# Key-value product accumulation moved to the TAILS bank, with chunk slots released by the tensor engine

A Trainium2 kernel in raw Bass, reviewed for correctness before it was run.

## The reference

~~~python
import numpy as np
import jax
import jax.numpy as jnp
def _softmax(x, axis=-1):
    return jax.nn.softmax(x, axis=axis)
def _gelu(x):
    return jax.nn.gelu(x, approximate=True)
def _silu(x):
    return jax.nn.silu(x)
def _sigmoid(x):
    return jax.nn.sigmoid(x)
def _layernorm(x, axis=-1, eps=1e-05):
    m = jnp.mean(x, axis=axis, keepdims=True)
    v = jnp.var(x, axis=axis, keepdims=True)
    return (x - m) / jnp.sqrt(v + eps)
def _scatter_add(tgt, idx, src, axis=0):
    return tgt.at[idx].add(src)
def _segment_sum(src, seg, n):
    return jax.ops.segment_sum(src, seg, n)
kernel_name = 'mk_gps_d1_gnn_r8_956198'
def setup_inputs(seed: int=0):
    np.random.seed(seed)
    _w = jnp.asarray
    def _rec_inputs():
        import jax
        import jax.numpy as jnp
        _gk = jax.random.key(seed)
        x = -0.0001126 + 1 * jax.random.normal(jax.random.fold_in(_gk, 1), (3750, 256), jnp.float32)
        src = jax.random.randint(jax.random.fold_in(_gk, 2), (120000,), 0, 3750, jnp.int32)
        dst = jnp.minimum((3750 * jax.random.uniform(jax.random.fold_in(_gk, 3), (120000,)) ** 2.0).astype(jnp.int32), 29999)
        _o = jnp.argsort(dst, stable=True)
        src = src[_o]
        dst = dst[_o]
        edge_type_8 = jax.random.randint(jax.random.fold_in(_gk, 12), (120000,), 0, 8, jnp.int32)
        return (x, src, dst, edge_type_8)
    x, src, dst, edge_type_8 = _rec_inputs()
    def _L0_gnn_setup():
        import jax, jax.numpy as jnp
        import numpy as np
        N_NODES = 3750
        N_EDGES = 60000
        IN_FEAT = 256
        OUT_FEAT = 256
        N_RELS = 8
        N_HEADS = 4
        HEAD_DIM = OUT_FEAT // N_HEADS
        LEAKY_SLOPE = 0.2
        key = jax.random.key(seed)
        ks = jax.random.split(key, 8)
        inputs = jax.random.normal(ks[0], (N_NODES, IN_FEAT), dtype=jnp.float32)
        conv_weights = jax.random.normal(ks[1], (N_RELS, N_HEADS, IN_FEAT, HEAD_DIM), dtype=jnp.float32) * (1.0 / np.sqrt(IN_FEAT))
        attn_l = jax.random.normal(ks[2], (N_RELS, N_HEADS, HEAD_DIM), dtype=jnp.float32) * 0.1
        attn_r = jax.random.normal(ks[3], (N_RELS, N_HEADS, HEAD_DIM), dtype=jnp.float32) * 0.1
        h_bias = jax.random.normal(ks[4], (OUT_FEAT,), dtype=jnp.float32) * 0.02
        edge_src = jax.random.randint(ks[5], (N_EDGES,), 0, N_NODES, dtype=jnp.int32)
        edge_dst = jax.random.randint(ks[6], (N_EDGES,), 0, N_NODES, dtype=jnp.int32)
        edge_type = jax.random.randint(ks[7], (N_EDGES,), 0, N_RELS, dtype=jnp.int32)
        return {'inputs': inputs, 'conv_weights': conv_weights, 'attn_l': attn_l, 'attn_r': attn_r, 'h_bias': h_bias, 'edge_src': edge_src, 'edge_dst': edge_dst, 'edge_type': edge_type}
    _L0_gnn_all = _L0_gnn_setup()
    _L0_gnn_in = {k: v for k, v in _L0_gnn_all.items() if k in ('conv_weights', 'attn_l', 'attn_r', 'h_bias')}
    del _L0_gnn_all
    def _L0_mix_setup():
        import jax, jax.numpy as jnp
        import numpy as np
        HEADS = 8
        DIM_HEAD = 64
        EPS = 1e-05
        def _inst_norm(t):
            mu = jnp.mean(t, axis=-1, keepdims=True)
            var = jnp.var(t, axis=-1, keepdims=True)
            return (t - mu) / jnp.sqrt(var + EPS)
        key = jax.random.key(seed)
        k1, k2, k3, k4 = jax.random.split(key, 4)
        b, n, dim = (4, 1024, 256)
        inner = HEADS * DIM_HEAD
        x = jax.random.normal(k1, (b, n, dim), dtype=jnp.float32)
        w_qkv = jax.random.normal(k2, (dim, 3 * inner), dtype=jnp.float32) * (1.0 / DIM_HEAD)
        w_out = jax.random.normal(k3, (inner, dim), dtype=jnp.float32) * dim ** (-0.5)
        b_out = jax.random.normal(k4, (dim,), dtype=jnp.float32) * 0.01
        return {'x': x, 'w_qkv': w_qkv, 'w_out': w_out, 'b_out': b_out}
    _L0_mix_all = _L0_mix_setup()
    _L0_mix_in = {k: v for k, v in _L0_mix_all.items() if k in ('w_qkv', 'w_out', 'b_out')}
    del _L0_mix_all
    def _L0_ffn_setup():
        import jax, jax.numpy as jnp
        import numpy as np
        B, S, D = (8, 512, 256)
        H = 4 * D
        CAPACITY = 0.5
        key = jax.random.key(seed)
        ks = jax.random.split(key, 6)
        x = jax.random.normal(ks[0], (B, S, D), dtype=jnp.float32)
        attention_mask = jnp.zeros((B, 1, 1, S), dtype=jnp.float32)
        wr = jax.random.normal(ks[1], (D, 1), dtype=jnp.float32) * 0.02
        br = jnp.zeros((1,), dtype=jnp.float32)
        w1 = jax.random.normal(ks[2], (D, H), dtype=jnp.float32) * 0.02
        b1 = jnp.zeros((H,), dtype=jnp.float32)
        w2 = jax.random.normal(ks[3], (H, D), dtype=jnp.float32) * 0.02
        b2 = jnp.zeros((D,), dtype=jnp.float32)
        return {'x': x, 'attention_mask': attention_mask, 'wr': wr, 'br': br, 'w1': w1, 'b1': b1, 'w2': w2, 'b2': b2}
    _L0_ffn_all = _L0_ffn_setup()
    _L0_ffn_in = {k: v for k, v in _L0_ffn_all.items() if k in ('attention_mask', 'wr', 'br', 'w1', 'b1', 'w2', 'b2')}
    del _L0_ffn_all
    return {'x': x, 'src': src, 'dst': dst, 'edge_type_8': edge_type_8, 'L0_gnn_conv_weights': _L0_gnn_in['conv_weights'], 'L0_gnn_attn_l': _L0_gnn_in['attn_l'], 'L0_gnn_attn_r': _L0_gnn_in['attn_r'], 'L0_gnn_h_bias': _L0_gnn_in['h_bias'], 'L0_mix_w_qkv': _L0_mix_in['w_qkv'], 'L0_mix_w_out': _L0_mix_in['w_out'], 'L0_mix_b_out': _L0_mix_in['b_out'], 'L0_ffn_attention_mask': _L0_ffn_in['attention_mask'], 'L0_ffn_wr': _L0_ffn_in['wr'], 'L0_ffn_br': _L0_ffn_in['br'], 'L0_ffn_w1': _L0_ffn_in['w1'], 'L0_ffn_b1': _L0_ffn_in['b1'], 'L0_ffn_w2': _L0_ffn_in['w2'], 'L0_ffn_b2': _L0_ffn_in['b2']}
def reference(x, src, dst, edge_type_8, L0_gnn_conv_weights, L0_gnn_attn_l, L0_gnn_attn_r, L0_gnn_h_bias, L0_mix_w_qkv, L0_mix_w_out, L0_mix_b_out, L0_ffn_attention_mask, L0_ffn_wr, L0_ffn_br, L0_ffn_w1, L0_ffn_b1, L0_ffn_w2, L0_ffn_b2):
    import jax
    import jax.numpy as jnp
    def _L0_gnn_ref(inputs, conv_weights, attn_l, attn_r, h_bias, edge_src, edge_dst, edge_type):
        import jax, jax.numpy as jnp
        import numpy as np
        N_NODES = 3750
        N_EDGES = 60000
        IN_FEAT = 256
        OUT_FEAT = 256
        N_RELS = 8
        N_HEADS = 4
        HEAD_DIM = OUT_FEAT // N_HEADS
        LEAKY_SLOPE = 0.2
        feat_all = jnp.einsum('ni,rhid->rnhd', inputs, conv_weights)
        feat_src_e = feat_all[edge_type, edge_src]
        feat_dst_e = feat_all[edge_type, edge_dst]
        el = jnp.sum(feat_src_e * attn_l[edge_type], axis=-1)
        er = jnp.sum(feat_dst_e * attn_r[edge_type], axis=-1)
        e = jax.nn.leaky_relu(el + er, negative_slope=LEAKY_SLOPE)
        m = jax.ops.segment_max(e, edge_dst, num_segments=N_NODES)
        ex = jnp.exp(e - m[edge_dst])
        denom = jax.ops.segment_sum(ex, edge_dst, num_segments=N_NODES)
        alpha = ex / denom[edge_dst]
        h = jax.ops.segment_sum(alpha[..., None] * feat_src_e, edge_dst, num_segments=N_NODES)
        h = h.reshape(N_NODES, OUT_FEAT) + h_bias
        return h
    def _L0_mix_ref(x, w_qkv, w_out, b_out):
        import jax, jax.numpy as jnp
        import numpy as np
        HEADS = 8
        DIM_HEAD = 64
        EPS = 1e-05
        def _inst_norm(t):
            mu = jnp.mean(t, axis=-1, keepdims=True)
            var = jnp.var(t, axis=-1, keepdims=True)
            return (t - mu) / jnp.sqrt(var + EPS)
        b, n, dim = x.shape
        qkv = x @ w_qkv
        q, k, v = jnp.split(qkv, 3, axis=-1)
        to_heads = lambda t: t.reshape(b, n, HEADS, DIM_HEAD).transpose(0, 2, 1, 3)
        q, k, v = (to_heads(q), to_heads(k), to_heads(v))
        k = _inst_norm(k)
        v = _inst_norm(v)
        dots = jnp.einsum('bhnd,bhne->bhde', k, v)
        out = jnp.einsum('bhnd,bhde->bhne', q, dots) * (1.0 / n)
        out = out.transpose(0, 2, 1, 3).reshape(b, n, HEADS * DIM_HEAD)
        return out @ w_out + b_out
    def _L0_ffn_ref(x, attention_mask, wr, br, w1, b1, w2, b2):
        import jax, jax.numpy as jnp
        import numpy as np
        B, S, D = (8, 512, 256)
        H = 4 * D
        CAPACITY = 0.5
        b, s, d = x.shape
        weights = (jnp.einsum('bsd,do->bso', x, wr) + br)[..., 0]
        k = max(1, int(CAPACITY * s))
        kk = k - 1 if k > 1 else 1
        _, idx = jax.lax.top_k(weights, k)
        sel_idx = idx[:, :kk]
        sel = jnp.take_along_axis(x, sel_idx[:, :, None], axis=1)
        h = jax.nn.gelu(jnp.einsum('bkd,dh->bkh', sel, w1) + b1)
        y = jnp.einsum('bkh,hd->bkd', h, w2) + b2
        w_sel = jnp.take_along_axis(weights, sel_idx, axis=1)
        y = y * w_sel[..., None]
        batch_idx = jnp.arange(b)[:, None]
        processed = jnp.zeros_like(x).at[batch_idx, sel_idx].set(y)
        return processed + x
    xn = _layernorm(x, axis=-1)
    x = x + _L0_gnn_ref(xn, L0_gnn_conv_weights, L0_gnn_attn_l, L0_gnn_attn_r, L0_gnn_h_bias, src, dst, edge_type_8) + _L0_mix_ref(xn[None], L0_mix_w_qkv, L0_mix_w_out, L0_mix_b_out)[0]
    x = x + _L0_ffn_ref(_layernorm(x, axis=-1)[None], L0_ffn_attention_mask, L0_ffn_wr, L0_ffn_br, L0_ffn_w1, L0_ffn_b1, L0_ffn_w2, L0_ffn_b2)[0]
    return x
_drawn_inputs = setup_inputs
def setup_inputs(seed=0):
    import zlib
    import numpy as np
    out = dict(_drawn_inputs(seed))
    spreads = {'L0_ffn_b1': (0.0, 0.8), 'L0_ffn_b2': (0.0, 0.691)}
    factors = {'L0_gnn_h_bias': 3.075,
     'L0_mix_b_out': 6.54,
     'L0_ffn_wr': 3.806,
     'L0_ffn_w1': 4.348,
     'L0_ffn_w2': 4.061}
    for name, (base, spread) in spreads.items():
        noise = np.random.default_rng([zlib.crc32(name.encode()), seed]).standard_normal(out[name].shape)
        drawn = base * np.exp(spread * noise) if base else spread * noise
        out[name] = jnp.asarray(drawn.astype(out[name].dtype))
    for name, factor in factors.items():
        out[name] = (out[name] * factor).astype(out[name].dtype)
    return out
~~~

## The kernel before

This version passed the check below.

Parts that the change does not touch are left out, as marked.

~~~python
import concourse.bass as bass
from concourse import mybir
from contextlib import ExitStack
NODES, DIM = 3750, 256
P = 128
NODE_TILES = -(-NODES // P)
NODES_PAD = NODE_TILES * P
RELS, HEADS, HEAD_DIM = 8, 4, 64
HEAD_COLS = HEAD_DIM + 1
ROW = HEADS * HEAD_COLS
EDGES = 120000
CHUNK_COLS = 15
SLOTS = 3
CHUNK_EDGES = P * CHUNK_COLS
CHUNKS = -(-EDGES // CHUNK_EDGES)
EDGES_PAD = CHUNKS * CHUNK_EDGES
CE = CHUNK_COLS * HEADS
MIX_HEADS, MIX_DIM = 8, 64
INNER = MIX_HEADS * MIX_DIM
HIDDEN = 4 * DIM
HID_TILES = HIDDEN // P
SELECTED = NODES // 2 - 1
GROUP_TILES = 3
GROUPS = NODE_TILES // GROUP_TILES
GROUP_TOKENS = GROUP_TILES * P
ITERS = CHUNKS // SLOTS
KV_ITERS = NODE_TILES // 2
MIX_ITERS = ITERS - KV_ITERS
MIX_TILES = NODE_TILES // MIX_ITERS
SEARCH_ROW = 504
SEARCH_ROWS = EDGES_PAD // SEARCH_ROW
PART_EDGES = EDGES_PAD // P
PIECE = 105
PIECES = PART_EDGES // PIECE
EPS = 1e-5
SLOPE = 0.2
BIG = 1e38
# ... lines 38 to 40 left out
def gps_layer(nc, a, out):
    f32, i32, bf16 = mybir.dt.float32, mybir.dt.int32, mybir.dt.bfloat16
    ALU, ACT, AX = mybir.AluOpType, mybir.ActivationFunctionType, mybir.AxisListType
    ds = bass.ds
    ctx = ExitStack()
    with ctx:
        def sb(name, shape, dt=f32, where=ctx):
            return where.enter_context(nc.sbuf_tensor(name, shape, dt))
        def sem(name):
            return ctx.enter_context(nc.semaphore(name))
        def dram(name, shape):
            return nc.dram_tensor(name, shape, f32, kind="Internal").ap()
# ... lines 53 to 69 left out
        ET = CHUNKS * CHUNK_COLS
# ... lines 71 to 81 left out
        psum = ctx.enter_context(nc.psum_tensor("psum", [P, 8, 512], f32))
        def tile_of(tensor, t):
            return tensor[:, ds(t, 1), :].rearrange("p o d -> p (o d)")
        def moments(dve, then, lo, hi, eps=EPS):
# ... lines 86 to 103 left out
        HALF = NODE_TILES // 2
        LOGITS = RELS * HEADS
        marks = {}
        with ExitStack() as st:
# ... lines 108 to 281 left out
            def _(pool):
                pool.memset(ident[:], 0.0).then_inc(const_ready, 1)
                for tile, pattern, step in ((iota_free, [[1, P]], 0), (block_base, [[P, NODE_TILES + 1]], 0),
                                            (node_id, [[P, NODE_TILES]], 1), (kind_no, [[1, RELS]], 0)):
                    pool.iota(tile[:], pattern=pattern, base=0, channel_multiplier=step,
                              allow_small_or_imprecise_dtypes=True).then_inc(const_ready, 1)
                pool.wait_ge(const_ready, 5)
                pool.affine_select(out=ident[:], in_=ident[:], compare_op=ALU.not_equal, fill=1.0, base=0,
                                   pattern=[[-1, P]], channel_multiplier=1).then_inc(const_ready, 2)
                def gather(out_, table_, idx, rows_, signal):
                    pool.indirect_dma_start(out=out_, out_offset=None, in_=table_,
                                            in_offset=bass.IndirectOffsetOnAxis(ap=idx, axis=0),
                                            bounds_check=rows_ - 1, oob_is_err=True).then_inc(signal, 16)
                pool.wait_ge(flat_stored, 16)
                pool.wait_ge(setup_done, marks["rows"])
# ... lines 297 to 313 left out
            def _(act):
# ... lines 315 to 363 left out
                for u in range(2):
                    act.wait_ge(store[u], 16 * (NODE_TILES // 2) + 16)
            @block.tensor
            def _(pe):
                pe.sem_inc(xt_psum, 2)
                pe.wait_ge(const_ready, 7)
                def transposes(t, u):
                    pe.wait_ge(xn_ready, t + 1)
                    for k in range(2):
                        last = nc.tensor.transpose(psum[:, u, k * P:(k + 1) * P], xn[:, u, k * P:(k + 1) * P], ident[:])
                    last.then_inc(xt_psum, 1)
                pe.wait_ge(setup_done, marks["dst weights"])
                with pe.Fori(0, NODE_TILES // 2) as i:
                    for u in range(2):
                        transposes(i * 2 + u, u)
                    for u in range(2):
                        t = i * 2 + u
                        pe.wait_ge(xt_ready, t + 1)
                        for k in range(2):
                            last = nc.tensor.matmul(psum[:, 6 + u, 0:LOGITS], xt[:, u, k], conv_er[:, k],
                                                    start=(k == 0), stop=(k == 1))
                        last.then_inc(logit_psum, 1)
                def tile(t, u, ahead):
                    pe.wait_ge(xt_ready, t + NODE_TILES + 1)
                    for r in range(RELS):
                        pe.wait_ge(feat_ready, RELS * t + r + 1)
                        for k in range(2):
                            last = nc.tensor.matmul(psum[:, 2 + r % 4, 0:ROW], xt[:, u, k],
                                                    conv[:, k, r * HEADS:(r + 1) * HEADS, :].rearrange("p h c -> p (h c)"),
                                                    start=(k == 0), stop=(k == 1))
                        last.then_inc(feat_psum, 1)
                        if r == RELS // 4 and ahead:
                            transposes(t + 1 + NODE_TILES, 1 - u)
                transposes(NODE_TILES, 0)
                pe.wait_ge(setup_done, marks["src weights"])
                with pe.Fori(0, NODE_TILES // 2 - 1) as i:
                    for u in range(2):
                        tile(i * 2 + u, u, True)
                tile(NODE_TILES - 2, 0, True)
                tile(NODE_TILES - 1, 1, False)
        PREP = 15
        gathered = [sem(f"gathered{u}") for u in range(SLOTS)]
        er_in = [sem(f"er_in{u}") for u in range(SLOTS)]
        idx_staged, chunk_free, chunk_done, prep, er_seen = (sem(n) for n in ("idx_staged", "chunk_free", "chunk_done", "prep", "er_seen"))
        masks_ready, masks_free, tails_psum, masks_copied, carries_psum, exp_ready = sem("masks_ready"), sem("masks_free"), sem("tails_psum"), sem("masks_copied"), sem("carries_psum"), sem("exp_ready")
        onehot_ready, sums_psum, acc_step = sem("onehot_ready"), sem("sums_psum"), sem("acc_step")
        main_init, mixw_in, bias_in, centred = sem("main_init"), sem("mixw_in"), sem("bias_in"), sem("centred")
        xnb_ready, xtb_psum, xtb_ready, kv_psum = sem("xnb_ready"), sem("xtb_psum"), sem("xtb_ready"), sem("kv_psum")
        squares_ready, v_ready, var_ready, stdb_ready = sem("squares_ready"), sem("v_ready"), sem("var_ready"), sem("stdb_ready")
        rk_ready, k_ready, dots_psum, dots_added = sem("rk_ready"), sem("k_ready"), sem("dots_psum"), sem("dots_added")
        wq_psum, wq_ready, g_psum, g_ready, eff_psum, eff_ready = (sem(n) for n in ("wq_psum", "wq_ready", "g_psum", "g_ready", "eff_psum", "eff_ready"))
        dots_masked, mix_psum, mix_added = sem("dots_masked"), sem("mix_psum"), sem("mix_added")
        PAIRS = MIX_HEADS // 2
        TAILS, SMALL, SUMS, MORE, KEYS, VALUES = 0, 1, 2, 5, 6, 7
        with ExitStack() as st:
            rows = sb("rows", [P, SLOTS, CHUNK_COLS, ROW], f32, st)
            er = sb("er", [P, SLOTS, CHUNK_COLS, HEADS], f32, st)
            idx_now = sb("idx_now", [P, SLOTS, CHUNK_COLS], i32, st)
            onehot = sb("onehot", [P, SLOTS + 1, CHUNK_COLS, P], f32, st)
            e = sb("e", [P, CE], f32, st)
            lin = sb("lin", [P, CE], f32, st)
# ... lines 425 to 441 left out
            wqkv = sb("wqkv", [P, 2, 3 * INNER], f32, st)
            wout = sb("wout", [P, PAIRS, DIM], f32, st)
            bias = sb("bias", [1, 2, DIM], f32, st)
            bsum = sb("bsum", [1, DIM], f32, st)
# ... lines 446 to 448 left out
            xt = sb("xtb", [P, 2, 2, P], f32, st)
            kv_work = sb("kv_work", [P, 6, INNER], f32, st)
            squares, ks, vs = kv_work[:, 0:2], kv_work[:, 2:4], kv_work[:, 4:6]
            wqt = kv_work[:, 0:2].rearrange("p a n -> p (a n)").rearrange("p (a k n) -> p a k n", a=PAIRS, k=2)
            g = kv_work[:, 2:4].rearrange("p a n -> p (a n)").rearrange("p (a n) -> p a n", a=PAIRS)
            kv_var = sb("kv_var", [P, 2 * MIX_HEADS], f32, st)
            kv_prod = sb("kv_prod", [P, MIX_HEADS], f32, st)
            rk = sb("rk", [P, MIX_HEADS], f32, st)
            dots = sb("dots", [P, PAIRS, P], f32, st)
            dots_diag = sb("dots_diag", [P, PAIRS, P], f32, st)
            eff = sb("eff", [P, 2, DIM], f32, st)
            block = st.enter_context(nc.Block())
            def schedule(each):
                eng, body, between = each
                with eng.Fori(0, KV_ITERS) as i:
                    for u in range(SLOTS):
                        body(i * SLOTS + u, i, u, "kv", True)
                between()
                with eng.Fori(KV_ITERS, ITERS - 1) as i:
                    for u in range(SLOTS):
                        body(i * SLOTS + u, i, u, "mix", True)
                for u in range(SLOTS):
                    body((ITERS - 1) * SLOTS + u, ITERS - 1, u, "mix", u < SLOTS - 1)
# ... lines 472 to 475 left out
            def _(sp):
# ... lines 477 to 479 left out
                sp.dma_start(bias[:, 1], a["b_out"].rearrange("(o n) -> o n", o=1)).then_inc(bias_in, 16)
                by_chunk = edge_logits.rearrange("(t p c) h -> t p (c h)", p=P, c=CHUNK_COLS)
                with sp.Fori(0, ITERS) as i:
                    for u in range(SLOTS):
                        t = i * SLOTS + u
                        sp.wait_ge(chunk_free, t + 1)
                        sp.sem_inc(er_seen, 1)
                        sp.dma_start(er[:, u].rearrange("p c h -> p (c h)"),
                                     by_chunk[ds(t, 1)].rearrange("o p n -> (o p) n")).then_inc(er_in[u], 16)
            @block.gpsimd
            def _(pool):
                pool.sem_inc(chunk_free, SLOTS)
                with pool.Fori(0, ITERS) as i:
                    for u in range(SLOTS):
                        t = i * SLOTS + u
                        pool.wait_ge(chunk_free, t + 1)
                        pool.tensor_copy(idx_now[:, u], feat_idx[:, ds(t * CHUNK_COLS, CHUNK_COLS)]).then_inc(idx_staged, 1)
                        pool.wait_ge(idx_staged, t + 1)
                        pool.sem_inc(staged_seen, 1)
                        for c in range(CHUNK_COLS):
                            pool.indirect_dma_start(out=rows[:, u, c], out_offset=None, in_=features,
                                                    in_offset=bass.IndirectOffsetOnAxis(ap=idx_now[:, u, c:c + 1], axis=0),
                                                    bounds_check=NODES_PAD * RELS - 1, oob_is_err=True).then_inc(gathered[u], 16)
            def hc(tile, n=CE):
                return tile[:, 0:n].rearrange("p (h c) -> p h c", h=HEADS)
            def by_head(edge_data, t):
                return edge_data[:, ds(t * CHUNK_COLS, CHUNK_COLS)].unsqueeze(1).to_broadcast([P, HEADS, CHUNK_COLS])
            @block.vector
            def _(dve):
                dve.memset(acc[:], 0.0).then_inc(main_init, 1)
                dve.memset(carry_f[:], -BIG).then_inc(main_init, 1)
                dve.memset(carry_b[:], -BIG).then_inc(main_init, 1)
                dve.memset(ones_b[:], 1.0).then_inc(main_init, 1)
                dve.memset(dots[:], 0.0).then_inc(main_init, 1)
                dve.memset(dots_diag[:], 0.0).then_inc(main_init, 1)
                dve.memset(psum[:, MORE, :], 0.0).then_inc(main_init, 1)
                dve.wait_ge(main_init, 7)
                dve.sem_inc(acc_step, 1)
                dve.wait_ge(mixw_in, 32)
                wkv = [wqkv[:, k, INNER:3 * INNER].rearrange("p (h d) -> p h d", d=MIX_DIM) for k in range(2)]
                for k in range(2):
                    dve.tensor_reduce(hmean[:, k], wkv[k], AX.X, ALU.add).then_inc(centred, 1)
                dve.wait_ge(centred, 2)
                dve.tensor_scalar(hmean[:], hmean[:], 1.0 / MIX_DIM, None, ALU.mult).then_inc(centred, 1)
                dve.wait_ge(centred, 3)
                for k in range(2):
                    dve.tensor_tensor(wkv[k], wkv[k], hmean[:, k].unsqueeze(2).to_broadcast([P, 2 * MIX_HEADS, MIX_DIM]),
                                      ALU.subtract).then_inc(centred, 1)
                dve.wait_ge(bias_in, 32)
                dve.tensor_tensor(bsum[:], bias[:, 0], bias[:, 1], ALU.add).then_inc(centred, 1)
                def after(t, n):
                    dve.wait_ge(prep, PREP * t + n)
                def front(t, i, u):
                    dve.wait_ge(gathered[u], (i + 1) * 16 * CHUNK_COLS)
                    dve.wait_ge(er_in[u], (i + 1) * 16)
                    dve.tensor_tensor(hc(lin), rows[:, u, :, HEAD_DIM::HEAD_COLS].rearrange("p c h -> p h c"),
                                      er[:, u].rearrange("p c h -> p h c"), ALU.add).then_inc(prep, 2)
# ... lines 537 to 545 left out
                def across(t, u):
                    dve.wait_ge(masks_copied, t + 1)
                    dve.tensor_tensor_scan(out=carry_f[:, u, 1:P + 1], data0=pass_t[:, 0:P], data1=psum[0:HEADS, TAILS, 0:P],
                                           initial=carry_f[:, u, 0:1], op0=ALU.add, op1=ALU.max)
                    dve.tensor_tensor_scan(out=carry_b[:, 0:P][:, ::-1], data0=pass_t[:, P:2 * P][:, ::-1],
                                           data1=psum[0:HEADS, TAILS, P:2 * P][:, ::-1],
                                           initial=-BIG, op0=ALU.add, op1=ALU.max).then_inc(prep, 1)
                def numerators(t, u):
# ... lines 554 to 557 left out
                    dve.tensor_tensor(hc(reach), by_head(first_run, t),
                                      from_prev[:].unsqueeze(2).to_broadcast([P, HEADS, CHUNK_COLS]), ALU.add)
                    dve.tensor_copy(carry_f[:, (u + 1) % SLOTS, 0:1], carry_f[:, u, P:P + 1]).then_inc(prep, 1)
                    after(t, 8)
                    dve.tensor_tensor(seg_max[:], seg_max[:], reach[:], ALU.max).then_inc(prep, 1)
                    after(t, 9)
                    dve.tensor_tensor(hc(reach), by_head(last_run, t),
                                      from_next[:].unsqueeze(2).to_broadcast([P, HEADS, CHUNK_COLS]), ALU.add).then_inc(prep, 1)
                    after(t, 10)
                    dve.tensor_tensor(seg_max[:], seg_max[:], reach[:], ALU.max).then_inc(prep, 1)
# ... lines 568 to 573 left out
                    dve.tensor_tensor(row4, row4, hc(ex).rearrange("p h c -> p c h").unsqueeze(3).to_broadcast(
                        [P, CHUNK_COLS, HEADS, HEAD_COLS]), ALU.mult).then_inc(prep, 1)
                    after(t, 14)
                    dve.tensor_copy(row4[:, :, :, HEAD_DIM], hc(ex).rearrange("p h c -> p c h")).then_inc(prep, 1)
                def blocks(t):
                    return [dve.value_load(last_block[P - 1:P, ds(t + j, 1)], min_val=0, max_val=NODE_TILES - 1) for j in range(2)]
                def one_hot(z, t, b):
                    dve.scalar_tensor_tensor(onehot[:, z], iota_free[:].unsqueeze(1).to_broadcast([P, CHUNK_COLS, P]),
                                             block_base[:, ds(b, 1)],
                                             dst_f[:, ds(t * CHUNK_COLS, CHUNK_COLS)].unsqueeze(2).to_broadcast([P, CHUNK_COLS, P]),
                                             ALU.add, ALU.is_equal).then_inc(onehot_ready, 1)
                def block_sums(b):
                    return acc[:, ds(b, 1)].rearrange("p o h c -> p (o h) c")
                def add_first(t, u, b):
                    dve.wait_ge(sums_psum, t + b + 1)
                    dve.wait_ge(acc_step, 3 * t + b + 1)
                    dve.tensor_scalar(factor[:], psum[:, SMALL, 16:16 + HEADS], 1.0, None, ALU.add).then_inc(acc_step, 1)
                    dve.wait_ge(acc_step, 3 * t + b + 2)
                    dve.tensor_tensor(scaled[:], block_sums(b), factor[:].unsqueeze(2).to_broadcast([P, HEADS, HEAD_COLS]),
                                      ALU.mult).then_inc(acc_step, 1)
                    dve.wait_ge(acc_step, 3 * t + b + 3)
                    dve.tensor_tensor(block_sums(b), scaled[:], psum[:, SUMS + u, 0:ROW].rearrange("p (h c) -> p h c", h=HEADS),
                                      ALU.add).then_inc(acc_step, 1)
                def kv_variance(k, z):
                    dve.wait_ge(squares_ready, 2 * k + 2)
                    dve.tensor_reduce(kv_var[:], squares.rearrange("p a (h d) -> p (a h) d", d=MIX_DIM), AX.X,
                                      ALU.add).then_inc(var_ready, 1)
                    dve.wait_ge(var_ready, 3 * k + 1)
                    dve.tensor_scalar(kv_var[:], kv_var[:], 1.0 / MIX_DIM, EPS, ALU.mult, ALU.add).then_inc(var_ready, 1)
                    dve.wait_ge(var_ready, 3 * k + 2)
                    dve.tensor_tensor(kv_prod[:], kv_var[:, 0:MIX_HEADS], kv_var[:, MIX_HEADS:], ALU.mult).then_inc(var_ready, 1)
                def kv_scale(k, z):
                    dve.wait_ge(stdb_ready, k + 1)
                    dve.reciprocal(rk[:], rk[:]).then_inc(rk_ready, 1)
                    dve.wait_ge(rk_ready, k + 1)
                    keys = ks[:, z].rearrange("p (h d) -> p h d", d=MIX_DIM)
                    dve.tensor_tensor(keys, keys, rk[:].unsqueeze(2).to_broadcast([P, MIX_HEADS, MIX_DIM]), ALU.mult).then_inc(k_ready, 1)
                def kv_add(n):
                    dve.wait_ge(dots_psum, n + 1)
                    flat_dots = dots[:].rearrange("p a b -> p (a b)")
                    dve.tensor_tensor(flat_dots, flat_dots, psum[:, MORE, :], ALU.add).then_inc(dots_added, 1)
                front(0, 0, 0)
                across(0, 0)
                one_hot(0, 0, 0)
                numerators(0, 0)
                def body(t, i, u, phase, more):
                    first, last = blocks(t)
                    k = i * 2 + u - 1
                    if more:
                        front(t + 1, i + (u + 1) // SLOTS, (u + 1) % SLOTS)
                        across(t + 1, (u + 1) % SLOTS)
                    if phase == "kv" and u != 1:
                        kv_add(i * 2 + u // 2)
                    with dve.If(first < last):
                        one_hot(SLOTS, t, first + 1)
                        with dve.If(first + 1 < last):
                            add_first(t, u, first)
                            with dve.Fori(first + 2, last + 1) as b:
                                dve.wait_ge(sums_psum, t + b)
                                dve.tensor_tensor(block_sums(b - 1), block_sums(b - 1),
                                                  psum[:, MORE, 0:ROW].rearrange("p (h c) -> p h c", h=HEADS), ALU.add).then_inc(acc_step, 1)
                                one_hot(SLOTS, t, b)
                    if more:
                        one_hot((u + 1) % SLOTS, t + 1, last)
                        numerators(t + 1, (u + 1) % SLOTS)
                    if phase == "kv" and u:
                        kv_variance(k, u - 1)
                    with dve.If(last < first + 2):
                        add_first(t, u, first)
                    with dve.If(first < last):
                        dve.wait_ge(sums_psum, t + last + 1)
                        dve.tensor_tensor(block_sums(last), block_sums(last),
                                          psum[:, MORE, 0:ROW].rearrange("p (h c) -> p h c", h=HEADS), ALU.add).then_inc(acc_step, 1)
                    dve.sem_inc(chunk_free, 1)
                    dve.sem_inc(chunk_done, 1)
                    if phase == "kv" and u:
                        kv_scale(k, u - 1)
                def between():
                    kv_add(NODE_TILES)
                    dve.wait_ge(dots_added, NODE_TILES + 1)
                    for lo in (0, MIX_DIM):
                        dve.tensor_scalar(dots_diag[lo:lo + MIX_DIM, :, lo:lo + MIX_DIM], dots[lo:lo + MIX_DIM, :, lo:lo + MIX_DIM],
                                          1.0 / NODES, None, ALU.mult).then_inc(dots_masked, 1)
                    dve.wait_ge(g_psum, 1)
                    dve.tensor_copy(g.rearrange("p a b -> p (a b)").rearrange("p (a b) -> p a b", a=2), psum[:, KEYS:KEYS + 2, :]).then_inc(g_ready, 1)
                    dve.wait_ge(eff_psum, 1)
                    dve.tensor_copy(eff[:].rearrange("p a b -> p (a b)"), psum[:, TAILS, :]).then_inc(eff_ready, 1)
                def mixed_body(t, i, u, phase, more):
                    body(t, i, u, phase, more)
                    if phase == "mix":
                        pair = list(mix_tiles(i, u))
                        dve.wait_ge(mix_psum, pair[-1][0] + 1)
                        for n, z in pair:
                            dve.tensor_tensor(tile_of(x_res, n), tile_of(x_res, n), psum[:, VALUES, z * DIM:(z + 1) * DIM],
                                              ALU.add).then_inc(mix_added, 1)
                schedule((dve, mixed_body, between))
            @block.scalar
            def _(act):
                def norm(n, t, z):
# ... lines 673 to 678 left out
                def masks(t, first=False):
                    if not first:
                        act.wait_ge(tails_psum, t)
                        act.sem_inc(masks_free, 1)
                        act.wait_ge(prep, PREP * t - PREP + 4)
                    nc.scalar.copy(hc(mask_f), by_head(prev_mask, t))
# ... lines 685 to 687 left out
                def maxima(t):
                    act.wait_ge(tails_psum, t + 1)
                    nc.scalar.copy(pass_t[:], psum[0:HEADS, TAILS, 2 * P:4 * P]).then_inc(masks_copied, 1)
                def exponentials(t):
                    act.wait_ge(prep, PREP * t + 12)
                    nc.scalar.activation(ex[:], arg[:], ACT.Exp).then_inc(exp_ready, 1)
                masks(0, True)
                maxima(0)
                exponentials(0)
                def body(t, i, u, phase, more):
                    k = i * 2 + u
                    pair = [(n + NODE_TILES, n, z) for n, z in mix_tiles(i, u)] if phase == "mix" else []
                    if phase == "kv" and u < 2:
                        norm(k, k, u)
                    for n, tile, z in pair:
                        norm(n, tile, z)
                    if more:
                        masks(t + 1)
                        maxima(t + 1)
                    if phase == "kv" and u < 2:
                        evacuate(k, k + 1, u, VALUES, 0)
                    for n, tile, z in pair:
                        evacuate(n, pair[-1][0] + 1, z, KEYS, z * DIM)
                    if more:
                        exponentials(t + 1)
                    if phase == "kv" and u:
                        act.wait_ge(var_ready, 3 * (k - 1) + 3)
                        nc.scalar.activation(rk[:], kv_prod[:], ACT.Sqrt).then_inc(stdb_ready, 1)
                    if phase == "kv" and u < 2:
                        act.wait_ge(kv_psum, k + 1)
                        for j in range(2):
                            nc.scalar.activation(squares[:, j], psum[:, KEYS + j, :], ACT.Square).then_inc(squares_ready, 1)
                        nc.scalar.copy(ks[:, u], psum[:, KEYS, :])
                        nc.scalar.copy(vs[:, u], psum[:, VALUES, :]).then_inc(v_ready, 1)
                def between():
                    act.wait_ge(wq_psum, 1)
                    nc.scalar.copy(wqt.rearrange("p a k n -> p (a k n)").rearrange("p (b n) -> p b n", b=2),
                                   psum[:, KEYS:KEYS + 2, :]).then_inc(wq_ready, 1)
                schedule((act, body, between))
            @block.tensor
            def _(pe):
                pe.sem_inc(xtb_psum, 2)
                pe.sem_inc(mix_added, 1)
                pe.sem_inc(chunk_done, 1)
                pe.sem_inc(dots_psum, 1)
                def tails(t):
                    pe.wait_ge(prep, PREP * t + 4)
                    for j, tile in enumerate((hc(max_f)[:, :, CHUNK_COLS - 1], hc(max_b)[:, :, 0], pass_now[:, 0], pass_now[:, 1])):
                        last = nc.tensor.matmul(psum[0:HEADS, TAILS, j * P:(j + 1) * P], tile, ident[:], start=True, stop=True)
                    last.then_inc(tails_psum, 1)
                def carries(t, u):
                    pe.wait_ge(prep, PREP * t + 6)
                    nc.tensor.matmul(psum[:, SMALL, 0:HEADS], carry_f[:, u, 0:P], ident[0:HEADS, 0:HEADS], start=True, stop=True)
                    nc.tensor.matmul(psum[:, SMALL, HEADS:2 * HEADS], carry_b[:, 1:P + 1], ident[0:HEADS, 0:HEADS],
                                     start=True, stop=True).then_inc(carries_psum, 1)
                def step(t, u, b, z, bank, between=lambda c: None):
                    pe.wait_ge(onehot_ready, t + b + 1)
                    if z < SLOTS:
                        pe.wait_ge(prep, PREP * t + PREP)
                    for c in range(CHUNK_COLS):
                        last = nc.tensor.matmul(psum[:, bank, 0:ROW], onehot[:, z, c], rows[:, u, c],
                                                start=(c == 0), stop=(c == CHUNK_COLS - 1))
                        between(c)
                    last.then_inc(sums_psum, 1)
                tails(0)
                carries(0, 0)
                pe.wait_ge(centred, 6)
                def transposes(n, z, bank, at):
                    pe.wait_ge(xnb_ready, n + 1)
                    for j in range(2):
                        last = nc.tensor.transpose(psum[:, bank, at + j * P:at + (j + 1) * P], xn[:, z, j * P:(j + 1) * P], ident[:])
                    last.then_inc(xtb_psum, 1)
                def body(t, i, u, phase, more):
                    first = pe.value_load(last_block[P - 1:P, ds(t, 1)], min_val=0, max_val=NODE_TILES - 1)
                    last_b = pe.value_load(last_block[P - 1:P, ds(t + 1, 1)], min_val=0, max_val=NODE_TILES - 1)
                    k = i * 2 + u
                    pair = list(mix_tiles(i, u)) if phase == "mix" else []
                    def mix():
                        if pair:
                            pe.wait_ge(mix_added, pair[0][0] + 1)
                        for n, z in pair:
                            pe.wait_ge(xtb_ready, n + NODE_TILES + 1)
                            nc.tensor.matmul(psum[:, VALUES, z * DIM:(z + 1) * DIM], ones_b[:], bsum[:], start=True, stop=False)
                            for half in range(2):
                                last = nc.tensor.matmul(psum[:, VALUES, z * DIM:(z + 1) * DIM], xt[:, z, half], eff[:, half],
                                                        start=False, stop=(half == 1))
                            last.then_inc(mix_psum, 1)
                    def between_products(c):
                        if c == 7:
                            pe.wait_ge(chunk_done, t + 1)
                            nc.tensor.matmul(psum[:, SMALL, 16:16 + HEADS], onehot[0:1, u, 0, :], decay[:, u], start=True, stop=True)
                        if more and c == 3:
                            tails(t + 1)
                        if c == 5 and phase == "kv" and u < 2:
                            transposes(k, u, VALUES, 0)
                        if c == 5:
                            for n, z in pair:
                                transposes(n + NODE_TILES, z, KEYS, z * DIM)
                        if more and c == 8:
                            carries(t + 1, (u + 1) % SLOTS)
                        if c == CHUNK_COLS - 2:
                            mix()
                    step(t, u, first, u, SUMS + u, between_products)
                    with pe.If(first < last_b):
                        with pe.Fori(first + 1, last_b + 1) as b:
                            step(t, u, b, SLOTS, MORE)
                    if phase == "kv" and u < 2:
                        pe.wait_ge(xtb_ready, k + 1)
                        for j in range(2):
                            for half in range(2):
                                last = nc.tensor.matmul(psum[:, KEYS + j, :], xt[:, u, half], wqkv[:, half, (1 + j) * INNER:(2 + j) * INNER],
                                                        start=(half == 0), stop=(half == 1))
                        last.then_inc(kv_psum, 1)
                    if phase == "kv" and u:
                        pe.wait_ge(v_ready, k)
                        pe.wait_ge(k_ready, k)
                        for j in range(PAIRS):
                            last = nc.tensor.matmul(psum[:, MORE, j * P:(j + 1) * P], vs[:, u - 1, j * P:(j + 1) * P],
                                                    ks[:, u - 1, j * P:(j + 1) * P], start=True, stop=True)
                        last.then_inc(dots_psum, 1)
                def between():
                    for j in range(PAIRS):
                        for half in range(2):
                            n = (2 * j + half) * P
                            last = nc.tensor.transpose(psum[:, KEYS + n // 512, n % 512:n % 512 + P], wqkv[:, half, j * P:(j + 1) * P], ident[:])
                    last.then_inc(wq_psum, 1)
                    pe.wait_ge(dots_masked, 2)
                    pe.wait_ge(wq_ready, 1)
                    for j in range(PAIRS):
                        n = j * DIM
                        last = nc.tensor.matmul(psum[:, KEYS + n // 512, n % 512:n % 512 + DIM], dots_diag[:, j], wout[:, j], start=True, stop=True)
                    last.then_inc(g_psum, 1)
                    pe.wait_ge(g_ready, 1)
                    for half in range(2):
                        for j in range(PAIRS):
                            last = nc.tensor.matmul(psum[:, TAILS, half * DIM:(half + 1) * DIM], wqt[:, j, half], g[:, j],
                                                    start=(j == 0), stop=(j == PAIRS - 1))
                    last.then_inc(eff_psum, 1)
                    pe.wait_ge(eff_ready, 1)
                schedule((pe, body, between))
        tail_step, ln2_std, wts_in, small_in = sem("tail_step"), sem("ln2_std"), sem("wts_in"), sem("small_in")
        wt_psum, wt_ready, w_stored, w_row_in = sem("wt_psum"), sem("wt_ready"), sem("w_stored"), sem("w_row_in")
        xf_staged, xf_psum, xf_ready = sem("xf_staged"), sem("xf_psum"), sem("xf_ready")
        h_psum, h_ready, y_psum, y_ready, ones_ready = (sem(n) for n in ("h_psum", "h_ready", "y_psum", "y_ready", "ones_ready"))
        out_ready, out_stored = sem("out_ready"), sem("out_stored")
        HEAD_GROUPS = 3
        OUT_TILES = 5
        with ExitStack() as st:
# ... lines 836 to 951 left out
            def _(act):
# ... lines 953 to 961 left out
                def evacuate(g):
                    for j in range(GROUP_TILES):
                        act.wait_ge(xf_psum, GROUP_TILES * g + j + 1 + GROUP_TILES)
                        nc.scalar.copy(xft[:, :, j * P:(j + 1) * P], psum[:, j % 2, 0:2 * P].rearrange("p (k n) -> p k n", k=2)).then_inc(xf_ready, 1)
                def group(g, more=True):
                    if more:
                        stage(g + 1)
# ... lines 969 to 995 left out
            def _(pe):
                pe.sem_inc(xf_psum, GROUP_TILES)
                def transposes(g):
                    for j in range(GROUP_TILES):
# ... lines 1000 to 1004 left out
                        last.then_inc(xf_psum, 1)
                def group(g, more=True):
                    pe.wait_ge(xf_ready, GROUP_TILES * g + GROUP_TILES)
                    for c in range(HID_TILES):
# ... lines 1009 to 1031 left out
                pe.wait_ge(tail_step, marks["weight"])
                nc.tensor.matmul(psum[0:NODE_TILES, 7, 0:P], weight[:], ident[:], start=True, stop=True).then_inc(wt_psum, 1)
                group(4)
                with pe.Fori(5, GROUPS - 1) as g:
                    group(g)
                group(GROUPS - 1, False)
def kernel(x, src, dst, edge_type_8, L0_gnn_conv_weights, L0_gnn_attn_l, L0_gnn_attn_r, L0_gnn_h_bias,
# ... lines 1039 to 1071 left out
    aps = {k[3:]: nc.dram_tensor(k, v.shape, mybir.dt.from_np(v.dtype), kind="ExternalInput").ap() for k, v in arrays.items()}
    out = nc.dram_tensor("out", (NODES, DIM), mybir.dt.float32, kind="ExternalOutput").ap()
# ... lines 1074 to 1077 left out
~~~

## The change

The change takes the per-tile key-value products out of the MORE bank, which the edge sums also need, and puts them in TAILS while that bank is idle between two chunks' tails. The products now run inside the edge-sum matmul stream, one tile late. Zeros in `kv_work` and one initial count on `v_ready` and `k_ready` make the first product harmless. `kv_add` moves to the end of the vector body, and the tensor engine releases a chunk's slot as soon as its own matmuls have read the rows, so that gathers start earlier.

~~~diff
--- before.py
+++ after.py
@@ -511,9 +511,9 @@
                 dve.memset(carry_b[:], -BIG).then_inc(main_init, 1)
                 dve.memset(ones_b[:], 1.0).then_inc(main_init, 1)
                 dve.memset(dots[:], 0.0).then_inc(main_init, 1)
                 dve.memset(dots_diag[:], 0.0).then_inc(main_init, 1)
-                dve.memset(psum[:, MORE, :], 0.0).then_inc(main_init, 1)
+                dve.memset(kv_work[:], 0.0).then_inc(main_init, 1)
                 dve.wait_ge(main_init, 7)
                 dve.sem_inc(acc_step, 1)
                 dve.wait_ge(mixw_in, 32)
                 wkv = [wqkv[:, k, INNER:3 * INNER].rearrange("p (h d) -> p h d", d=MIX_DIM) for k in range(2)]
@@ -610,9 +610,9 @@
                     dve.tensor_tensor(keys, keys, rk[:].unsqueeze(2).to_broadcast([P, MIX_HEADS, MIX_DIM]), ALU.mult).then_inc(k_ready, 1)
                 def kv_add(n):
                     dve.wait_ge(dots_psum, n + 1)
                     flat_dots = dots[:].rearrange("p a b -> p (a b)")
-                    dve.tensor_tensor(flat_dots, flat_dots, psum[:, MORE, :], ALU.add).then_inc(dots_added, 1)
+                    dve.tensor_tensor(flat_dots, flat_dots, psum[:, TAILS, :], ALU.add).then_inc(dots_added, 1)
                 front(0, 0, 0)
                 across(0, 0)
                 one_hot(0, 0, 0)
                 numerators(0, 0)
@@ -621,10 +621,8 @@
                     k = i * 2 + u - 1
                     if more:
                         front(t + 1, i + (u + 1) // SLOTS, (u + 1) % SLOTS)
                         across(t + 1, (u + 1) % SLOTS)
-                    if phase == "kv" and u != 1:
-                        kv_add(i * 2 + u // 2)
                     with dve.If(first < last):
                         one_hot(SLOTS, t, first + 1)
                         with dve.If(first + 1 < last):
                             add_first(t, u, first)
@@ -643,12 +641,13 @@
                     with dve.If(first < last):
                         dve.wait_ge(sums_psum, t + last + 1)
                         dve.tensor_tensor(block_sums(last), block_sums(last),
                                           psum[:, MORE, 0:ROW].rearrange("p (h c) -> p h c", h=HEADS), ALU.add).then_inc(acc_step, 1)
-                    dve.sem_inc(chunk_free, 1)
                     dve.sem_inc(chunk_done, 1)
                     if phase == "kv" and u:
                         kv_scale(k, u - 1)
+                    if phase == "kv" and u != 1:
+                        kv_add(i * 2 + u // 2)
                 def between():
                     kv_add(NODE_TILES)
                     dve.wait_ge(dots_added, NODE_TILES + 1)
                     for lo in (0, MIX_DIM):
@@ -728,9 +727,11 @@
             def _(pe):
                 pe.sem_inc(xtb_psum, 2)
                 pe.sem_inc(mix_added, 1)
                 pe.sem_inc(chunk_done, 1)
-                pe.sem_inc(dots_psum, 1)
+                pe.sem_inc(v_ready, 1)
+                pe.sem_inc(k_ready, 1)
+                pe.wait_ge(main_init, 7)
                 def tails(t):
                     pe.wait_ge(prep, PREP * t + 4)
                     for j, tile in enumerate((hc(max_f)[:, :, CHUNK_COLS - 1], hc(max_b)[:, :, 0], pass_now[:, 0], pass_now[:, 1])):
                         last = nc.tensor.matmul(psum[0:HEADS, TAILS, j * P:(j + 1) * P], tile, ident[:], start=True, stop=True)
@@ -739,8 +740,15 @@
                     pe.wait_ge(prep, PREP * t + 6)
                     nc.tensor.matmul(psum[:, SMALL, 0:HEADS], carry_f[:, u, 0:P], ident[0:HEADS, 0:HEADS], start=True, stop=True)
                     nc.tensor.matmul(psum[:, SMALL, HEADS:2 * HEADS], carry_b[:, 1:P + 1], ident[0:HEADS, 0:HEADS],
                                      start=True, stop=True).then_inc(carries_psum, 1)
+                def products(n, z):
+                    pe.wait_ge(v_ready, n + 1)
+                    pe.wait_ge(k_ready, n + 1)
+                    for j in range(PAIRS):
+                        last = nc.tensor.matmul(psum[:, TAILS, j * P:(j + 1) * P], vs[:, z, j * P:(j + 1) * P],
+                                                ks[:, z, j * P:(j + 1) * P], start=True, stop=True)
+                    last.then_inc(dots_psum, 1)
                 def step(t, u, b, z, bank, between=lambda c: None):
                     pe.wait_ge(onehot_ready, t + b + 1)
                     if z < SLOTS:
                         pe.wait_ge(prep, PREP * t + PREP)
@@ -784,29 +792,27 @@
                             for n, z in pair:
                                 transposes(n + NODE_TILES, z, KEYS, z * DIM)
                         if more and c == 8:
                             carries(t + 1, (u + 1) % SLOTS)
+                        if c == CHUNK_COLS - 4 and phase == "kv" and u != 1:
+                            products(i * 2 + u // 2, 1 - u // 2)
                         if c == CHUNK_COLS - 2:
                             mix()
                     step(t, u, first, u, SUMS + u, between_products)
                     with pe.If(first < last_b):
                         with pe.Fori(first + 1, last_b + 1) as b:
                             step(t, u, b, SLOTS, MORE)
+                    pe.wait_ge(sums_psum, t + last_b + 1)
+                    pe.sem_inc(chunk_free, 1)
                     if phase == "kv" and u < 2:
                         pe.wait_ge(xtb_ready, k + 1)
                         for j in range(2):
                             for half in range(2):
                                 last = nc.tensor.matmul(psum[:, KEYS + j, :], xt[:, u, half], wqkv[:, half, (1 + j) * INNER:(2 + j) * INNER],
                                                         start=(half == 0), stop=(half == 1))
                         last.then_inc(kv_psum, 1)
-                    if phase == "kv" and u:
-                        pe.wait_ge(v_ready, k)
-                        pe.wait_ge(k_ready, k)
-                        for j in range(PAIRS):
-                            last = nc.tensor.matmul(psum[:, MORE, j * P:(j + 1) * P], vs[:, u - 1, j * P:(j + 1) * P],
-                                                    ks[:, u - 1, j * P:(j + 1) * P], start=True, stop=True)
-                        last.then_inc(dots_psum, 1)
                 def between():
+                    products(NODE_TILES, 1)
                     for j in range(PAIRS):
                         for half in range(2):
                             n = (2 * j + half) * P
                             last = nc.tensor.transpose(psum[:, KEYS + n // 512, n % 512:n % 512 + P], wqkv[:, half, j * P:(j + 1) * P], ident[:])
~~~

## The check

The check is the build for the chip, then a run in the instruction-level simulator with its race detector on. The run must end, and the outputs must be finite and agree with the reference within bounds. The ways it can end:

A. it passes
B. a data race: two accesses to the same memory (SBUF, PSUM or DRAM) that nothing orders, a PSUM bank conflict among them
C. a semaphore race: a wait that different increments can meet, or an increment or clear that is not ordered with a wait and can change what the wait sees
D. deadlock or hang: instructions wait on each other for ever, whether the build finds the cycle, the simulator stops, or the run times out
E. NaN or inf turns up in an output or on the way
F. wrong values: finite, but they differ from the reference by more than the check allows
G. a read of memory that was never written or still holds another tile's data, or an access out of bounds
H. the build refuses the kernel: no space, an operand or instruction that the hardware rules do not allow, or a check of the builder such as low-precision accumulation
I. the chip stops the program with an error

## The review, before the run

**Product counts.** `NODE_TILES` is 30 and `KV_ITERS` is 15. `products` runs with n = 2i at u=0 and n = 2i+1 at u=2, then n = 30 in `between`, which makes 31 calls. `kv_add` uses the same n values, and `dots_added` reaches the awaited 31. Product n covers tile n-1. With the initial count, `v_ready` and `k_ready` reach n+1 exactly when tile n-1 is ready. PE makes its initial increments before any `kv_psum`, so ACT and DVE cannot increment first.

**First product.** It reads `vs[:, 1]` and `ks[:, 1]`, which `dve.memset(kv_work[:], 0.0)` wrote. PE now waits `main_init` 7. MORE loses its memset, but only columns 0:ROW are read, after a `start=True` matmul. Safe.

**Slot release.** PE increments `chunk_free` after `pe.wait_ge(sums_psum, t + last_b + 1)`, which counts its own completed matmuls. DVE's use of `rows[u]` and `er[u]` ends before `prep` reaches 15t+15, and `step` waited for that. Gather completion reaches PE through DVE. Pool's initial +3 precedes PE's first increment by the same chain. Safe.

**Reuse of ks and vs.** ACT overwrites a slot only after a `kv_psum` whose matmuls follow that slot's product in PE order. Safe.

**TAILS inside the loop.** At c==3 PE writes `tails(t + 1)`. ACT reads it in `maxima`, and DVE reads it in `across` after `masks_copied`. At c==8 `carries` waits `prep` 15(t+1)+6, which follows `across`, so the product at c==11 finds the bank free. `kv_add` reads it at the end of DVE's body(t). The next `tails(t + 2)` waits on `front(t + 2)`, which DVE issues after that `kv_add`. Every product inside the loop is therefore covered.

**TAILS at the end of the kv phase.** This place deserves the least trust, because `between` has no `tails` wait before its product.

- In the last kv body (i=14, u=2), PE issues `products(29, 0)`, finishes the step, and goes directly to `products(NODE_TILES, 1)`.
- That call waits only for `v_ready` ≥ 31 and `k_ready` ≥ 31.
- On DVE the same body ends with `kv_scale(29, 1)`, which raises `k_ready` to 31. Only then does `kv_add(29)` read `psum[:, TAILS, :]`.
- The `k_ready` increment therefore comes before the read. `sums_psum` is PE's own count, and nothing on PE waits for `dots_added`.

PE can start overwriting TAILS with product 30 while DVE is still reading product 29. Both start when `kv_scale` completes, so they will probably overlap in time. The Trainium skill, "PSUM — Partial Sum Buffer", says that two engines on one bank and quadrant at once raise a collision.

The old order was safe. `kv_add(29)` stood before `kv_scale(29)` in the body, so the PE wait on `k_ready` covered the earlier read.

**dots at the same place.** `kv_add(29)` and `kv_add(30)` are now adjacent on DVE, and both read and write `dots`. The only wait between them is `dots_psum` ≥ 31, which does not depend on `kv_add(29)` finishing. The Trainium skill, "VectorE: DVE Perf Modes", says that program order does not make such a read safe. Inside the loop, the `after` waits separate successive adds.

**Rest of between.** The wq transposes into KEYS and VALUES come after the `v_ready` 31 wait. The `eff` write to TAILS comes after `dots_masked`. `g` overwrites `ks` only after `g_psum`. Safe.

**Deadlock.** Each product after the first needs a `kv_scale` from an earlier DVE body, and each `kv_add` in the loop needs a product that PE issues before that chunk's sums complete. No cycle. Build limits, shapes and dtypes do not change in kind.

Chances: A 7%, B 84%, C 3%, D 2%, E 0.5%, F 1.5%, G 1%, H 0.5%, I 0.5%.

Forecast: B

## The result

The version failed with a data race.

~~~text
PsumBankConflict: PSUM bank conflict (core 0): PE WRITE(psum) and the earlier DVE READ(psum) both use PSUM bank 0, partitions 0-31, and nothing orders them: the earlier instruction is DVE instruction #1717 and engine PE is only synchronized with DVE instructions through #1716. Two engines may not access one 2048-byte PSUM bank within the same 32-partition quadrant at the same time, reads included and whether or not their bytes overlap (here partitions 0-127 on DVE and 0-127 on PE): the bank is one single-ported RAM per partition and the hardware does not arbitrate. On trn2 the NEFF runs to completion and NRT reports TRAINIUM_NC_ERROR_TYPE_PSUM_COLLISION (NRT_EXEC_COMPLETED_WITH_ERR, code 1004), a colliding read can return corrupted data and a colliding Activation or DVE write is mostly dropped; measured for every pairing of a PE write, an Activation read or write and a DVE read or write in one block, clean across quadrants and across banks. Order the two with a semaphore wait, or put them on different banks. (neuron-cc's scheduler fences such pairs, in a pass concourse does not run; Tile serializes the accesses to each PSUM bank.)
Prior Instruction I-2460 : DVE TensorTensor wait:S[dots_psum]>=R[DVE_tmp_2453] out=[dt.float32@dots_set:[[512, 128], [1, 512]]] in=[dt.float32@dots_set:[[512, 128], [1, 512]], dt.float32@psum_set:[[4096, 128], [1, 512]]] op=AluOpType.add  update:S[dots_added]++1
Current Instruction I-4500 :  PE Matmult wait:S[k_ready]>=31 out=[dt.float32@psum_set:[[4096, 128], [1, 128]]] in=[dt.float32@kv_work_set+1536:[[3072, 128], [1, 128]], dt.float32@kv_work_set+2560:[[3072, 128], [1, 128]]] start_tensor_calc=True stop_tensor_calc=True tile_size=(128, 128) tile_position=(0, 0) 
~~~

## The repair

A later version passed the same check. Against the failing version:

~~~diff
--- before.py
+++ after.py
@@ -805,18 +805,19 @@
                     pe.sem_inc(chunk_free, 1)
                     if phase == "kv" and u < 2:
                         pe.wait_ge(xtb_ready, k + 1)
                         for j in range(2):
                             for half in range(2):
                                 last = nc.tensor.matmul(psum[:, KEYS + j, :], xt[:, u, half], wqkv[:, half, (1 + j) * INNER:(2 + j) * INNER],
                                                         start=(half == 0), stop=(half == 1))
                         last.then_inc(kv_psum, 1)
                 def between():
+                    pe.wait_ge(dots_added, NODE_TILES)
                     products(NODE_TILES, 1)
                     for j in range(PAIRS):
                         for half in range(2):
                             n = (2 * j + half) * P
                             last = nc.tensor.transpose(psum[:, KEYS + n // 512, n % 512:n % 512 + P], wqkv[:, half, j * P:(j + 1) * P], ident[:])
                     last.then_inc(wq_psum, 1)
                     pe.wait_ge(dots_masked, 2)
                     pe.wait_ge(wq_ready, 1)
                     for j in range(PAIRS):
~~~

## Why

**The fault.** The new `products(NODE_TILES, 1)` at the head of PE's `between` overwrites TAILS, and no wait ties it to the `kv_add` that still reads TAILS from the product before.

**Locating the pair.**
- The PE instruction waits for the constant `S[k_ready]>=31`. That is `pe.wait_ge(k_ready, n + 1)` with n = `NODE_TILES` = 30.
- Its operands are `kv_work_set+1536` and `kv_work_set+2560`, that is 3·512 and 5·512. These are `ks[:, 1]` and `vs[:, 1]`, so this is the first matmul of the call in `between`.
- The DVE instruction adds into `dots`, and its wait value is in a register, so it is a `kv_add` from the loop.
- The u=0 call of the last trip is covered by the `prep` waits of later `tails`. That leaves the u=2 call, with n = 14·2 + 1 = 29.

**Order of events.** In body i=14, u=2, PE issues `products(29, 0)` at c == 11. It finishes the edge sums and waits for `sums_psum`, which it raises itself. Because u is not below 2 it skips the `kv_psum` matmuls and enters `between`.

On DVE the same body ends in this order:

1. `kv_scale(29, 1)`
2. `kv_add(29)`

PE's initial count plus the 30 `kv_scale` calls bring `k_ready` to 31 exactly at step 1. PE may therefore write bank 0 from that moment, while step 2 reads `psum[:, TAILS, :]`. This matches the message: PE is "only synchronized with DVE instructions through #1716", and the reader is #1717, the next one.

**Why the loop was clean.** Between two products inside the loop, PE runs `tails`. Its `prep` wait needs the following chunk's `front`, which DVE issues after the previous `kv_add`. In `between` no `tails` stands before the product.

**Why the old order held.** `kv_add(29)` stood ahead of `kv_scale(29, 1)` in DVE order. The last product waited for `k_ready` 30, which without an initial count also came from `kv_scale(29, 1)`. That wait covered the read. Moving `kv_add` to the end of the body removed this cover.

**The repair.** One line, `pe.wait_ge(dots_added, NODE_TILES)`, is the whole change, and it cures the fault. Each `kv_add` raises `dots_added` by one on the add itself, so 30 means that `kv_add(0)` to `kv_add(29)` have finished reading the bank.

It cannot deadlock: `kv_add(29)` needs `dots_psum` 30, which PE's 30 loop products supply before `between`. The later version passed.

The same line also orders `kv_add(29)` before `kv_add(30)` on `dots`, since `kv_add(30)` waits for `dots_psum` 31, and that product now comes after the wait.

**Not settled.** The failing run stopped at the bank conflict, so whether the two adjacent adds on `dots` would have been reported by themselves is not shown. Nor is it shown that the two accesses overlapped in time; the message says that nothing orders them.

## On a chip

Yes, harm is likely. The Trainium skill, "PSUM — Partial Sum Buffer", measures a TensorE write against a VectorE read of one bank and quadrant as a collision that ends with status 1004 and can give the reader wrong data, so `dots` and everything built from it could be wrong. Both accesses are released at about the same point in the code, but their overlap on a chip was not run.

## The review in hindsight

The review was right, in letter and in place. The deciding step was to ask, at the loop's exit, which DVE instruction PE's last wait really covers: "The `k_ready` increment therefore comes before the read." The tool's #1716 and #1717 say the same.

It reached this by first naming what protects TAILS inside the loop, the `tails` wait on a later `front`, and then noticing that `between` has no such wait. It also compared the order of `kv_scale` and `kv_add` before and after the change.

Its second suspicion, the adjacent adds on `dots`, follows from the code. The failing run does not confirm it, because it stopped earlier, and the repair's wait closes it as well.

## What to carry to other kernels

When a read of a shared PSUM bank is moved later on its engine, list the semaphores that used to cover it: an increment that now stands before the read no longer says that the bank is free. Check the first access after a loop separately, since protection inside the loop may come from the next trip's waits, which the exit code may lack. A wait for operands to be ready does not by itself show that the output bank has been drained; wait for a count that the draining instruction itself, or a later compute instruction of its engine, raises.
